# A change to a kernel

A Trainium2 kernel in raw Bass. Each change is traced through the code before it is run; then its result is given, and at the end why.

## The inputs

From the reference program:

~~~python
kernel_name = 'mk_conv_seq_d2_conv_nchw128_r2_a7c1d2'
~~~

The reference program's inputs, by name, type and shape:

~~~text
x: float32 [4, 64, 32, 32]
L0_conv_norm_w: float32 [64]
L0_conv_norm_b: float32 [64]
L0_conv_Wq: float32 [64, 64]
L0_conv_bq: float32 [64]
L0_conv_Wk: float32 [64, 64]
L0_conv_bk: float32 [64]
L0_conv_Wv: float32 [64, 64]
L0_conv_bv: float32 [64]
L0_conv_Wo: float32 [64, 64]
L0_conv_bo: float32 [64]
L1_conv_gamma: float32 [64]
L1_conv_beta: float32 [64]
L1_conv_wq: float32 [64, 64]
L1_conv_bq: float32 [64]
L1_conv_wk: float32 [64, 64]
L1_conv_bk: float32 [64]
L1_conv_wv: float32 [64, 64]
L1_conv_bv: float32 [64]
L1_conv_wo: float32 [64, 64]
L1_conv_bo: float32 [64]
~~~

## The kernel

This version passes the check below. Parts that the changes do not touch are left out, as marked.

~~~python
from contextlib import ExitStack
import concourse.bass as bass
from concourse import mybir
ALU = mybir.AluOpType
ACT = mybir.ActivationFunctionType
AX = mybir.AxisListType
F32 = mybir.dt.float32
F32R = mybir.dt.float32r
P = 128
C = P // 2
WA = WB = 0
WQ, WK = WA, WA + C
NORM_W, NORM_B, BIAS_QK = P, P + 1, P + 2
VAL_T = P + 3
OUT_W = VAL_T + P
BIAS_O, BIAS_V = OUT_W + P, OUT_W + P + 1
LAYER_COLS = OUT_W + P + 2
EPS = (1e-5, 1e-6)
HEAD = 2
LAYERS = 2
RING = 3
CHUNKS = 4
QUARTER = P // 4
NEIGHBOUR = [lane ^ 1 for lane in range(32)]
def attention_pair(nc, x, layer_params, consts, out):
    B, _, HALF = x.shape
    N = 2 * HALF
    TILES = N // P
    UNITS = LAYERS * B
    LAST = UNITS - 1
    SCALE = float(C) ** -0.5
    JS = HALF // P
    POOL_ADDS = TILES - 2
    with ExitStack() as ctx:
        def sb(name, shape, dt=F32):
            return ctx.enter_context(nc.sbuf_tensor(name, shape, dt))
        def psum(name, shape):
            return ctx.enter_context(nc.psum_tensor(name, shape, F32))
        def sem(name):
            return ctx.enter_context(nc.semaphore(name))
        xs = sb("xs", [P, (LAYERS + 1) * B * HALF])
# ... lines 42 to 48 left out
        ones = sb("ones", [P, C])
# ... lines 50 to 68 left out
        neg_max = sb("neg_max", [P, TILES])
        max_cols = sb("max_cols", [P, TILES * C])
        max_rows = sb("max_rows", [TILES, P], F32R)
        probs = [sb(f"probs{t}", [P, N]) for t in range(TILES)]
        prob_sum = [sb(f"prob_sum{b}", [P, N]) for b in range(2)]
        attn = [sb(f"attn{b}", [P, HALF]) for b in range(2)]
        quarter_rden = sb("quarter_rden", [P, HALF // 2])
        rden = sb("rden", [P, HALF])
        ps_scores = [psum(f"ps_scores{b}", [P, N]) for b in range(2)]
        ps_max = psum("ps_max", [P, N])
        ps_attn = psum("ps_attn", [P, HALF])
        ps_misc = psum("ps_misc", [P, HALF])
# ... lines 81 to 86 left out
        wvo_zero = sem("wvo_zero")
        rows_zero = sem("rows_zero")
        cols_zero = sem("cols_zero")
        biases_set = sem("biases_set")
        setup_mm = sem("setup_mm")
        setup_done = sem("setup_done")
        stat_step = sem("stat_step")
# ... lines 94 to 109 left out
        v_copied = sem("v_copied")
        x_biased = sem("x_biased")
# ... lines 112 to 114 left out
        max_done = sem("max_done")
        max_joined = sem("max_joined")
        max_turned = sem("max_turned")
        max_staged = sem("max_staged")
        row_in = [sem(f"row_in{b}") for b in range(2)]
        scores_mm = sem("scores_mm")
        exp_done = sem("exp_done")
        pv_mm = sem("pv_mm")
        first_added = sem("first_added")
        added = sem("added")
        late_added = sem("late_added")
        den_mm = sem("den_mm")
        attn_copied = sem("attn_copied")
        quarter_done = sem("quarter_done")
        rden_in = sem("rden_in")
        rden_done = sem("rden_done")
        normed = sem("normed")
        final_done = sem("final_done")
        stored = sem("stored")
        def slot(unit):
            return slice(unit * HALF, (unit + 1) * HALF)
        def chunk(c):
            return slice(c * HALF // CHUNKS, (c + 1) * HALF // CHUNKS)
        def halves():
            return (slice(0, HALF), slice(HALF, N))
        def ring_count(unit):
            return 32 * (unit // RING + 1)
        def last_row(unit):
            return 32 * (unit // 2) if unit % 2 == 0 else 32 * (unit // 2 + 1)
        def low_count(later, head, unit):
            return (head, unit + 1) if unit < HEAD else (later, unit + 1 - HEAD)
        def quarter(q):
            return slice(q * QUARTER, (q + 1) * QUARTER)
        HI, LO = slice(0, HALF), slice(HALF, N)
        HI_X, LO_X = slice(N, N + HALF), slice(N + HALF, 2 * N)
        LATE = prob_sum[(LAST + 1) % 2]
        EARLY = 4
        block = ctx.enter_context(nc.Block())
        @block.sync
        def _(sp):
            for b in range(B):
                sp.dma_start(xs[:, slot(b)], x[b]).then_inc(x_in[b], 16)
            def swap_hi(u):
                t = keys[u % RING]
                sp.wait_ge(k_hi_done if u else first_k_hi, u if u else 1)
                sp.dma_start(t[0:C, HI_X].bitcast(F32), t[C:P, HI].bitcast(F32)).then_inc(hi_swapped[u % RING], 16)
                sp.dma_start(t[C:P, HI_X].bitcast(F32), t[0:C, HI].bitcast(F32)).then_inc(hi_swapped[u % RING], 16)
            def swap_lo(u):
                t = keys[u % RING]
                sp.wait_ge(*low_count(k_lo_done, head_k_lo, u))
                sp.dma_start(t[0:C, LO_X].bitcast(F32), t[C:P, LO].bitcast(F32)).then_inc(lo_swapped[u % RING], 16)
                sp.dma_start(t[C:P, LO_X].bitcast(F32), t[0:C, LO].bitcast(F32)).then_inc(lo_swapped[u % RING], 16)
            def place_rows(u):
                sp.wait_ge(max_staged, u + 1)
                if u == 1:
                    sp.wait_ge(rows_zero, 1)
                for n in range(2):
                    row = q_row[u % 2][n * C:n * C + 1, :].bitcast(F32).rearrange("p (t n) -> p t n", t=JS)
                    sp.dma_start(row, max_rows[n * JS:(n + 1) * JS, :].bitcast(F32)).then_inc(row_in[u % 2], 16)
            def spread_rden(u):
                sp.wait_ge(quarter_done, 2 * u + 2)
                if u:
                    sp.wait_ge(normed, u)
                for q in (0, 2):
                    for block in (q, q + 1):
                        sp.dma_start(rden[quarter(block), 0:HALF // 2],
                                     quarter_rden[quarter(q), :]).then_inc(rden_in, 16)
            def store(image, parts):
                unit = UNITS - B + image
                for part in range(parts):
                    sp.wait_ge(final_done, unit + 1 + part)
                    cols = slice(part * HALF // parts, (part + 1) * HALF // parts)
                    at = (unit + B) * HALF
                    sp.dma_start(out[image, :, cols], xs[:, at + cols.start:at + cols.stop]).then_inc(stored, 16)
            for u in range(2):
                swap_hi(u)
                swap_lo(u)
            for w in range(UNITS):
                if w:
                    spread_rden(w - 1)
                if w + 2 < UNITS:
                    swap_hi(w + 2)
                    swap_lo(w + 2)
                if w + 1 < UNITS:
                    place_rows(w + 1)
                if w > B:
                    store(w - 1 - B, 1)
            store(B - 1, CHUNKS)
            sp.wait_ge(stored, 16 * (B - 1 + CHUNKS))
        @block.gpsimd
        def _(pool):
            pool.memset(ones[:, :], 1.0).then_inc(ones_set, 1)
            pool.memset(minus_half[:, :], -0.5).then_inc(half_set, 1)
            for n in range(LAYERS):
                pool.memset(wvo[n][:, :], 0.0).then_inc(wvo_zero, 1)
            pool.memset(max_cols[:, :], 0.0).then_inc(cols_zero, 1)
            pool.memset(ones_r[:, :].bitcast(F32), 1.0).then_inc(ones_r_set, 1)
            def root(u):
                pool.wait_ge(var_ready, u + 1)
                if u:
                    pool.wait_ge(gain_ready, u)
                pool.tensor_tensor(rstd[:, :], var_eps[:, :], minus_half[:, :], ALU.pow).then_inc(rstd_ready, 1)
# ... lines 217 to 228 left out
            def add(u, t):
                pool.wait_ge(exp_done, TILES * u + t + 1)
                if t == 2:
                    pool.wait_ge(first_added, u + 1)
                else:
                    pool.wait_ge(added, POOL_ADDS * u + t - 2)
                total = prob_sum[u % 2]
                pool.tensor_tensor(total[:, :], total[:, :], probs[t][:, :], ALU.add).then_inc(added, 1)
            def finish(u):
                a = attn[u % 2]
                pool.wait_ge(rden_in, 128 * (u + 1))
                pool.wait_ge(attn_copied, u + 1)
                pool.tensor_tensor(a[:, :], a[:, :], rden[:, :], ALU.mult).then_inc(normed, 1)
                pool.wait_ge(normed, u + 1)
                pool.wait_ge(x_biased, u + 1)
                pool.tensor_tensor(xs[:, slot(u + B)], a[:, :], xs[:, slot(u)], ALU.add).then_inc(final_done, 1)
            def finish_last(u):
                a = attn[u % 2]
                at = (u + B) * HALF
                pool.wait_ge(attn_copied, u + 1)
                for c in range(CHUNKS):
                    cols = chunk(c)
                    pool.wait_ge(rden_done, c + 1)
                    pool.tensor_tensor(a[:, cols], a[:, cols], rden[:, cols], ALU.mult).then_inc(normed, 1)
                    pool.wait_ge(normed, u + c + 1)
                    pool.tensor_tensor(xs[:, at + cols.start:at + cols.stop], a[:, cols],
                                       xs[:, u * HALF + cols.start:u * HALF + cols.stop],
                                       ALU.add).then_inc(final_done, 1)
            pool.wait_ge(half_set, 1)
            root(0)
            pool.memset(q_row[1][:, :].bitcast(F32), 0.0).then_inc(rows_zero, 1)
            root(1)
            low_parts(0)
            low_parts(1)
            root(2)
            for w in range(UNITS):
                for t in range(2, TILES if w < LAST else EARLY):
                    add(w, t)
                    if t == 4 and w:
                        finish(w - 1)
                    if t == 2 and w == 0:
                        root(3)
                    if t == 5 and B <= w + 3 < UNITS:
                        root(w + 3)
                if w == LAST:
                    finish(w - 1)
            pool.wait_ge(x_biased, UNITS)
            finish_last(LAST)
        @block.scalar
        def _(act):
            act.dma_start(layer[0][:, :], layer_params[0]).then_inc(params_in[0], 16)
# ... lines 280 to 283 left out
            def spread_biases(n):
                act.wait_ge(params_in[n], 16)
                for rows in (slice(0, C), slice(C, P)):
                    act.activation(bias_q[n][rows, :], layer[n][0:C, BIAS_QK:BIAS_QK + 1], ACT.Copy)
                    mm = act.activation(bias_k[n][rows, :], layer[n][C:P, BIAS_QK:BIAS_QK + 1], ACT.Copy)
                mm.then_inc(biases_set, 1)
            def apply_norm(u):
                act.wait_ge(affine_ready, u + 1)
                if u:
                    act.wait_ge(v_mm, u)
                act.activation(h[:, :], xs[:, slot(u)], ACT.Identity, bias=shift[:, u:u + 1],
                               scale=gain[:, u:u + 1]).then_inc(h_ready, 1)
            def high_q(u):
                act.wait_ge(biases_set, u // B + 1)
                act.wait_ge(proj_mm, u + 1)
                act.activation(q_hi[u % RING][:, :], ps_scores[0][:, HI], ACT.Identity,
                               bias=bias_q[u // B][:, :]).then_inc(q_hi_done, 1)
            def high_k(u):
                act.activation(keys[u % RING][:, HI], ps_scores[0][:, LO], ACT.Identity,
                               bias=bias_k[u // B][:, :]).then_inc(k_hi_done, 1)
# ... lines 304 to 315 left out
            def copy_v(u):
                act.wait_ge(v_mm, u + 1)
                act.activation(vals[u % RING][:, :], ps_misc[:, :], ACT.Copy).then_inc(v_copied, 1)
            def bias_x(u):
                act.wait_ge(setup_done, u // B + 1)
                act.wait_ge(h_ready, u + 1)
                act.activation(xs[:, slot(u)], xs[:, slot(u)], ACT.Identity,
                               bias=out_const[u // B][:, :]).then_inc(x_biased, 1)
            def stage_first(u):
                act.wait_ge(max_turned, u + 1)
                act.activation(q_row[u % 2][:, :], ps_misc[:, :], ACT.Copy).then_inc(max_staged, 1)
            def stage_max(u):
                if u > 1:
                    act.wait_ge(row_in[(u - 1) % 2], last_row(u - 1))
                act.wait_ge(max_turned, u + 1)
                act.activation(max_rows[:, :], ps_misc[0:TILES, 0:P], ACT.Copy).then_inc(max_staged, 1)
            def exp(u, t):
                act.wait_ge(scores_mm, TILES * u + t + 1)
                if u:
                    act.wait_ge(pv_mm, TILES * (u - 1) + t + 1)
                    if t < 2:
                        act.wait_ge(first_added, u)
                    else:
                        act.wait_ge(added, POOL_ADDS * (u - 1) + t - 1)
                act.activation(probs[t][:, :], ps_scores[t % 2][:, :], ACT.Exp, scale=SCALE).then_inc(exp_done, 1)
            def copy_attn(u):
                act.wait_ge(pv_mm, TILES * (u + 1))
                if u >= 2:
                    act.wait_ge(final_done, u - 1)
                act.activation(attn[u % 2][:, :], ps_attn[:, :], ACT.Copy).then_inc(attn_copied, 1)
            def spread_rden(u):
                act.wait_ge(quarter_done, 2 * u + 2)
                if u:
                    act.wait_ge(normed, u)
                for q in (1, 3):
                    for block in (q - 1, q):
                        act.dma_start(rden[quarter(block), HALF // 2:HALF],
                                      quarter_rden[quarter(q), :]).then_inc(rden_in, 16)
            apply_norm(0)
            spread_biases(0)
# ... lines 356 to 369 left out
            for w in range(UNITS):
                prep = w + 2 < UNITS
                exp(w, 0)
                exp(w, 1)
                if prep:
                    apply_norm(w + 2)
                if w > 1:
                    copy_attn(w - 1)
                exp(w, 2)
                exp(w, 3)
                if prep:
                    high_q(w + 2)
                    high_k(w + 2)
                    bias_x(w + 2)
                if w:
                    spread_rden(w - 1)
                if prep:
                    copy_v(w + 2)
# ... lines 388 to 391 left out
                exp(w, 6)
                exp(w, 7)
                if w == 0:
                    copy_attn(0)
                    stage_max(1)
            copy_attn(LAST)
        @block.vector
        def _(dve):
            STEPS = 6
            def own_stats(u):
                if u >= B:
                    dve.wait_ge(final_done, u - B + 1)
                else:
                    dve.wait_ge(x_in[u], 16)
                dve.bn_stats(stats[:, 0:6], xs[:, slot(u)]).then_inc(stat_step, 1)
            def group_stats(u):
                base = STEPS * u
                dve.wait_ge(stat_step, base + 1)
                dve.stream_shuffle(stats[:, 6:12], stats[:, 0:6], NEIGHBOUR).then_inc(stat_step, 1)
                dve.wait_ge(stat_step, base + 2)
                dve.tensor_copy(stats[0:C, 12:24], stats[C:P, 0:12]).then_inc(stat_step, 1)
                dve.tensor_copy(stats[C:P, 12:24], stats[0:C, 0:12]).then_inc(stat_step, 1)
                dve.wait_ge(stat_step, base + 4)
                dve.bn_aggr(moments[:, :], stats[:, :]).then_inc(stat_step, 1)
                dve.wait_ge(stat_step, base + 5)
                if u:
                    dve.wait_ge(rstd_ready, u)
                dve.tensor_scalar(var_eps[:, :], moments[:, 1:2], EPS[u // B], None, ALU.add).then_inc(var_ready, 1)
                dve.tensor_scalar(neg_mean[:, :], moments[:, 0:1], -1.0, None, ALU.mult).then_inc(stat_step, 1)
            def affine(u):
                base = STEPS * u
                p = layer[u // B]
                dve.wait_ge(params_in[u // B], 16)
                dve.wait_ge(rstd_ready, u + 1)
                dve.tensor_scalar(gain[:, u:u + 1], rstd[:, :], p[:, NORM_W:NORM_W + 1], None,
                                  ALU.mult).then_inc(gain_ready, 1)
                dve.wait_ge(gain_ready, u + 1)
                dve.wait_ge(stat_step, base + 6)
                dve.tensor_scalar(shift[:, u:u + 1], neg_mean[:, :], gain[:, u:u + 1], p[:, NORM_B:NORM_B + 1],
                                  ALU.mult, ALU.add).then_inc(affine_ready, 1)
# ... lines 432 to 436 left out
            def low_q(u):
                dve.wait_ge(q_hi_done, u + 1)
                dve.scalar_tensor_tensor(out=q_lo[u % RING][:, :], in0=ps_scores[0][:, HI],
                                         scalar=bias_q[u // B][:, :], in1=q_hi[u % RING][:, :].bitcast(F32),
                                         op0=ALU.add, op1=ALU.subtract).then_inc(q_lo_done, 1)
            def low_k(u):
                dve.wait_ge(k_hi_done, u)
                dve.scalar_tensor_tensor(out=keys[u % RING][:, LO], in0=ps_scores[0][:, LO],
                                         scalar=bias_k[u // B][:, :], in1=keys[u % RING][:, HI].bitcast(F32),
                                         op0=ALU.add, op1=ALU.subtract).then_inc(k_lo_done, 1)
            def part(u, m, ps=ps_max):
                crossed, j = divmod(m, JS)
                at = 2 * j + crossed
                dve.wait_ge(max_mm, TILES * u + m + 1)
                dve.tensor_reduce(part_max[u % 2][:, at:at + 2 * JS + 1:2 * JS],
                                  ps[:, :].rearrange("p (g n) -> p g n", g=2), AX.X, ALU.max,
                                  negate=True).then_inc(max_done, 1)
            def join(u, joined):
                dve.wait_ge(max_done, TILES * (u + 1))
                if u > 1:
                    dve.wait_ge(max_turned, u)
                dve.tensor_reduce(joined, part_max[u % 2][:, :].rearrange("p (t s) -> p t s", s=2),
                                  AX.X, ALU.min).then_inc(max_joined, 1)
            def first_add(u):
                dve.wait_ge(exp_done, TILES * u + 2)
                if u >= 2:
                    dve.wait_ge(den_mm, u - 1)
                dve.tensor_tensor(prob_sum[u % 2][:, :], probs[0][:, :], probs[1][:, :],
                                  ALU.add).then_inc(first_added, 1)
            def reciprocal(u, c):
                cols = slice(c * P, (c + 1) * P)
                if c == 0:
                    dve.wait_ge(den_mm, u + 1)
                    if u:
                        dve.wait_ge(rden_in, 128 * u)
                dve.reciprocal(quarter_rden[:, cols], ps_misc[:, cols]).then_inc(quarter_done, 1)
            def setup(n):
                dve.wait_ge(setup_mm, n + 1)
# ... lines 475 to 478 left out
                    dve.tensor_copy(wvo[n][rows, half * C:half * C + C], ps_attn[rows, 0:C])
                dve.tensor_scalar(out_const[n][:, :], ps_attn[:, C:C + 1],
                                  layer[n][:, BIAS_O:BIAS_O + 1], None, ALU.add).then_inc(setup_done, 1)
            def add_late(t):
                dve.wait_ge(exp_done, TILES * LAST + t + 1)
                if t == EARLY + 1:
                    dve.wait_ge(den_mm, LAST)
                    first = probs[EARLY]
                else:
                    dve.wait_ge(late_added, t - EARLY - 1)
                    first = LATE
                dve.tensor_tensor(LATE[:, :], first[:, :], probs[t][:, :], ALU.add).then_inc(late_added, 1)
            own_stats(0)
            group_stats(0)
            affine(0)
# ... lines 494 to 526 left out
            join(1, neg_max[:, :])
            part(2, 0)
            part(2, 1)
            for w in range(1, UNITS):
                prep = w + 2 < UNITS
                nxt = w + 1 < UNITS
                if B <= w + 2 < UNITS:
                    own_stats(w + 2)
                    group_stats(w + 2)
                if nxt:
                    part(w + 1, 2)
                if B <= w + 2 < UNITS:
                    affine(w + 2)
                if nxt:
                    part(w + 1, 3)
                first_add(w)
                if nxt:
                    part(w + 1, 4)
                    part(w + 1, 5)
                reciprocal(w - 1, 0)
                reciprocal(w - 1, 1)
                if prep:
                    low_q(w + 2)
                    low_k(w + 2)
                if nxt:
                    part(w + 1, 6)
                    part(w + 1, 7)
                    join(w + 1, neg_max[:, :])
                if prep:
                    part(w + 2, 0)
                    part(w + 2, 1)
                if w == LAST:
                    for t in range(EARLY + 1, TILES - 1):
                        add_late(t)
            dve.wait_ge(normed, LAST)
            dve.wait_ge(den_mm, UNITS)
            for c in range(CHUNKS):
                dve.reciprocal(rden[:, chunk(c)], ps_misc[:, chunk(c)]).then_inc(rden_done, 1)
        @block.tensor
        def _(pe):
            def keep_warm(times, ps=ps_attn):
                for _ in range(times):
                    pe.matmul(ps[0:C, 2 * P:2 * P + C], ones[:, :], ones[:, :], start=True, stop=True)
            def max_after(parts, u, m):
                pe.wait_ge(max_done, parts)
                partial_max(u, m)
            def project(u):
# ... lines 574 to 581 left out
            def project_v(u):
                for j in range(JS):
                    cols = slice(j * P, (j + 1) * P)
                    mm = pe.matmul(ps_misc[:, cols], h[:, cols], wvo[u // B][:, :], start=True, stop=True)
                mm.then_inc(v_mm, 1)
# ... lines 587 to 597 left out
            def turn_first(u):
                pe.wait_ge(max_joined, u + 1)
                for j in range(JS):
                    cols = slice(j * P, (j + 1) * P)
                    for n in range(2):
                        at = (n * JS + j) * C
                        mm = pe.matmul(ps_misc[n * C:(n + 1) * C, cols], max_cols[:, at:at + C], ident,
                                       start=True, stop=True)
                mm.then_inc(max_turned, 1)
            def turn_max(u):
                pe.wait_ge(max_joined, u + 1)
                pe.transpose(ps_misc[0:TILES, 0:P], neg_max[:, :], ident).then_inc(max_turned, 1)
            def scores(u, t):
                q, ql, k, row = q_hi[u % RING], q_lo[u % RING], keys[u % RING], q_row[u % 2]
                if t == 0:
                    pe.wait_ge(lo_swapped[u % RING], ring_count(u))
                    pe.wait_ge(*low_count(q_lo_done, head_q_lo, u))
                g = TILES * u + t
                if g >= 2:
                    pe.wait_ge(exp_done, g - 1)
                ps = ps_scores[t % 2]
                n, j = divmod(t, JS)
                a, b = (1 - n) * N + j * P, n * N + j * P
                top, low = slice(0, C), slice(C, P)
                left, right = ps[:, HI], ps[:, LO]
                pe.matmul(left, k[top, a:a + P], q[top, :], start=True, stop=False)
                pe.matmul(right, k[low, b:b + P], q[low, :], start=True, stop=False)
                pe.matmul(left, k[top, a:a + P], ql[top, :], start=False, stop=False)
                pe.matmul(right, k[low, b:b + P], ql[low, :], start=False, stop=False)
                pe.matmul(left, k[top, a + HALF:a + HALF + P], q[top, :], start=False, stop=False)
                pe.matmul(right, k[low, b + HALF:b + HALF + P], q[low, :], start=False, stop=False)
                if t == 0:
                    if u:
                        pe.wait_ge(row_in[u % 2], last_row(u))
                    else:
                        pe.wait_ge(max_staged, 1)
                pe.matmul(left, ones_r[top, :], row[top, :], start=False, stop=True)
                pe.matmul(right, ones_r[low, :], row[low, :], start=False, stop=True).then_inc(scores_mm, 1)
            def values(u, t):
                if t == 0:
                    pe.wait_ge(v_copied, u + 1)
                    if u:
                        pe.wait_ge(attn_copied, u)
                pe.wait_ge(exp_done, TILES * u + t + 1)
                n, j = divmod(t, JS)
                v = vals[u % RING][:, j * P + n * C:j * P + n * C + C]
                for half, cols in enumerate(halves()):
                    mm = pe.matmul(ps_attn[half * C:(half + 1) * C, :], v, probs[t][:, cols],
                                   start=(t == 0), stop=(t == TILES - 1))
                mm.then_inc(pv_mm, 1)
            def denominators(u):
                pe.wait_ge(added, POOL_ADDS * (u + 1))
                for q in range(4):
                    mm = pe.matmul(ps_misc[q * QUARTER:(q + 1) * QUARTER, 0:HALF // 2], ones[:, 0:QUARTER],
                                   prob_sum[u % 2][:, q * HALF // 2:(q + 1) * HALF // 2], start=True, stop=True)
                mm.then_inc(den_mm, 1)
            def denominators_last(part):
                if part == 0:
                    pe.wait_ge(quarter_done, 2 * LAST)
                    pe.wait_ge(added, POOL_ADDS * LAST + EARLY - 2)
                elif part == 1:
                    pe.wait_ge(late_added, TILES - EARLY - 2)
                else:
                    pe.wait_ge(exp_done, TILES * UNITS)
                summed = (prob_sum[LAST % 2], LATE, probs[TILES - 1])[part]
                for half, cols in enumerate(halves()):
                    mm = pe.matmul(ps_misc[half * C:(half + 1) * C, :], ones[:, :], summed[:, cols],
                                   start=(part == 0), stop=(part == 2))
                if part == 2:
                    mm.then_inc(den_mm, 1)
            def setup(n):
                p = layer[n]
                pe.wait_ge(params_in[n], 16)
                pe.matmul(ps_attn[:, 0:C], p[0:C, VAL_T:VAL_T + P], p[0:C, OUT_W:OUT_W + C], start=True, stop=True)
                pe.matmul(ps_attn[:, C:C + 1], p[0:C, OUT_W:OUT_W + P], p[0:C, BIAS_V:BIAS_V + 1],
                          start=True, stop=True).then_inc(setup_mm, 1)
            pe.wait_ge(ones_set, 1)
            keep_warm(16, ps_scores[1])
# ... lines 676 to 717 left out
            values(0, 1)
            pe.wait_ge(exp_done, 3)
            project(2)
            max_after(TILES + 3, 1, 3)
            values(0, 2)
            project_v(2)
            values(0, 3)
            max_after(TILES + 4, 1, 4)
            pe.wait_ge(q_lo_done, 1)
            pe.wait_ge(k_lo_done, 1)
            scores(0, 4)
            scores(0, 5)
            max_after(TILES + 5, 1, 5)
            scores(0, 6)
            scores(0, 7)
            max_after(TILES + 6, 1, 6)
            values(0, 4)
            values(0, 5)
            max_after(TILES + 7, 1, 7)
            values(0, 6)
            values(0, 7)
            pe.wait_ge(v_copied, 3)
            turn_max(1)
            max_after(2 * TILES, 2, 0)
            max_after(2 * TILES + 1, 2, 1)
            for w in range(1, UNITS):
                prep = w + 2 < UNITS
                nxt = w + 1 < UNITS
                def next_max(m):
                    if m < TILES and nxt:
                        max_after(TILES * (w + 1) + m, w + 1, m)
                    elif m >= TILES and prep:
                        max_after(TILES * (w + 2) + m - TILES, w + 2, m - TILES)
                next_max(2)
                scores(w, 0)
# ... lines 753 to 760 left out
                next_max(5)
                pe.wait_ge(max_staged, w + 1)
                denominators(w - 1)
                if prep:
# ... lines 765 to 768 left out
                if prep:
                    pe.wait_ge(quarter_done, 2 * w)
                    project_v(w + 2)
                next_max(6)
# ... lines 773 to 778 left out
                values(w, 2)
                values(w, 3)
                next_max(8)
                if nxt:
                    if prep:
                        pe.wait_ge(v_copied, w + 3)
                    else:
                        pe.wait_ge(quarter_done, 2 * w)
                    turn_max(w + 1)
                scores(w, 6)
                scores(w, 7)
                next_max(9)
                values(w, 4)
                values(w, 5)
            denominators_last(0)
            values(LAST, 6)
            denominators_last(1)
            denominators_last(2)
            values(LAST, 7)
def pack_layer(np, wq, wk, bq, bk, v_rows, o_cols, bv, bo, norm_w, norm_b):
    C = wq.shape[0]
    p = np.zeros((P, LAYER_COLS), wq.dtype)
    for half, at in enumerate((WA, WB)):
# ... lines 802 to 812 left out
def kernel(**inputs):
# ... lines 814 to 818 left out
    B, C, H, W = x.shape
    half = H * W // 2
# ... lines 821 to 834 left out
    aps = [nc.dram_tensor(k, v.shape, F32, kind="ExternalInput").ap() for k, v in arrays.items()]
    out = nc.dram_tensor("out_dram", xh.shape, F32, kind="ExternalOutput").ap()
# ... lines 837 to 841 left out
~~~

## The check

Each version is built for the chip and then run in the instruction-level simulator with its race detector on. The run must end, and the outputs must be finite and agree with the reference within bounds. A version can fail by a data race, a semaphore race, a deadlock, NaN or inf, wrong values, a read of memory that it has not written, or a refusal by the build. The simulator fills memory that was never written with NaN and refuses most reads of bytes that still belong to an earlier tile. The race detector takes semaphore waits and drains, with what follows from them, as order. Queue order serves between TensorE's matmuls and transposes, except in the row-tile case below; on another engine it does not order a compute instruction's write after an earlier compute instruction's read, whatever the distance. It also counts as data races, when nothing orders them, two engines on one PSUM bank and 32-partition quadrant, reads included; two matmuls from different row tiles of one tiling mode into one bank and quadrant; and two Pool instructions in which different Q7 cores both read or both write the same 16 partitions, the cores being counted from each operand's start partition. A wait on an engine's compute instruction covers its earlier compute instructions. Most reads of SBUF or PSUM bytes last written under another tensor's name are refused, padding included.

## Change 1, to the kernel above

~~~diff
--- before.py
+++ after.py
@@ -19,7 +19,6 @@
 HEAD = 2
 LAYERS = 2
 RING = 3
-CHUNKS = 4
 QUARTER = P // 4
 NEIGHBOUR = [lane ^ 1 for lane in range(32)]
 def attention_pair(nc, x, layer_params, consts, out):
@@ -31,6 +30,7 @@
     SCALE = float(C) ** -0.5
     JS = HALF // P
     POOL_ADDS = TILES - 2
+    TAIL_ADDS = (4, 2)
     with ExitStack() as ctx:
         def sb(name, shape, dt=F32):
             return ctx.enter_context(nc.sbuf_tensor(name, shape, dt))
@@ -72,6 +72,8 @@
         probs = [sb(f"probs{t}", [P, N]) for t in range(TILES)]
         prob_sum = [sb(f"prob_sum{b}", [P, N]) for b in range(2)]
         attn = [sb(f"attn{b}", [P, HALF]) for b in range(2)]
+        late_sum = sb("late_sum", [P, N])
+        pick = sb("pick", [P, 4 * C])
         quarter_rden = sb("quarter_rden", [P, HALF // 2])
         rden = sb("rden", [P, HALF])
         ps_scores = [psum(f"ps_scores{b}", [P, N]) for b in range(2)]
@@ -87,6 +89,8 @@
         wvo_zero = sem("wvo_zero")
         rows_zero = sem("rows_zero")
         cols_zero = sem("cols_zero")
+        pick_zero = sem("pick_zero")
+        pick_set = sem("pick_set")
         biases_set = sem("biases_set")
         setup_mm = sem("setup_mm")
         setup_done = sem("setup_done")
@@ -122,19 +126,23 @@
         pv_mm = sem("pv_mm")
         first_added = sem("first_added")
         added = sem("added")
+        tail_paired = sem("tail_paired")
+        tail_added = sem("tail_added")
         late_added = sem("late_added")
         den_mm = sem("den_mm")
         attn_copied = sem("attn_copied")
         quarter_done = sem("quarter_done")
         rden_in = sem("rden_in")
-        rden_done = sem("rden_done")
+        last_spread = sem("last_spread")
+        last_rden = sem("last_rden")
         normed = sem("normed")
         final_done = sem("final_done")
+        tail_normed = sem("tail_normed")
+        tail_final = sem("tail_final")
+        last_half = sem("last_half")
         stored = sem("stored")
         def slot(unit):
             return slice(unit * HALF, (unit + 1) * HALF)
-        def chunk(c):
-            return slice(c * HALF // CHUNKS, (c + 1) * HALF // CHUNKS)
         def halves():
             return (slice(0, HALF), slice(HALF, N))
         def ring_count(unit):
@@ -147,8 +155,13 @@
             return slice(q * QUARTER, (q + 1) * QUARTER)
         HI, LO = slice(0, HALF), slice(HALF, N)
         HI_X, LO_X = slice(N, N + HALF), slice(N + HALF, 2 * N)
-        LATE = prob_sum[(LAST + 1) % 2]
         EARLY = 4
+        def pool_adds(unit):
+            return POOL_ADDS if unit < LAST - 1 else TAIL_ADDS[unit - LAST + 1]
+        def added_count(unit, t):
+            return POOL_ADDS * min(unit, LAST - 1) + (TAIL_ADDS[0] if unit == LAST else 0) + t - 1
+        def scores_buffer(unit, t):
+            return ps_scores[t % 2] if unit < LAST else (ps_scores[0], ps_scores[1], ps_max)[t % 3]
         block = ctx.enter_context(nc.Block())
         @block.sync
         def _(sp):
@@ -173,19 +186,30 @@
                     sp.dma_start(row, max_rows[n * JS:(n + 1) * JS, :].bitcast(F32)).then_inc(row_in[u % 2], 16)
             def spread_rden(u):
                 sp.wait_ge(quarter_done, 2 * u + 2)
-                if u:
+                if u == LAST - 1:
+                    sp.wait_ge(tail_normed, 1)
+                elif u:
                     sp.wait_ge(normed, u)
                 for q in (0, 2):
                     for block in (q, q + 1):
                         sp.dma_start(rden[quarter(block), 0:HALF // 2],
                                      quarter_rden[quarter(q), :]).then_inc(rden_in, 16)
-            def store(image, parts):
+                if u == LAST - 1:
+                    for q in (1, 3):
+                        for block in (q - 1, q):
+                            sp.dma_start(rden[quarter(block), HALF // 2:HALF],
+                                         quarter_rden[quarter(q), :]).then_inc(rden_in, 16)
+            def store(image):
                 unit = UNITS - B + image
-                for part in range(parts):
-                    sp.wait_ge(final_done, unit + 1 + part)
-                    cols = slice(part * HALF // parts, (part + 1) * HALF // parts)
-                    at = (unit + B) * HALF
-                    sp.dma_start(out[image, :, cols], xs[:, at + cols.start:at + cols.stop]).then_inc(stored, 16)
+                if unit < LAST - 2:
+                    sp.wait_ge(final_done, unit + 1)
+                else:
+                    sp.wait_ge(tail_final, unit - LAST + 3)
+                sp.dma_start(out[image], xs[:, slot(unit + B)]).then_inc(stored, 16)
+            def store_last():
+                at = (LAST + B) * HALF
+                sp.wait_ge(last_half, 1)
+                sp.dma_start(out[B - 1, :, 0:HALF // 2], xs[:, at:at + HALF // 2]).then_inc(stored, 16)
             for u in range(2):
                 swap_hi(u)
                 swap_lo(u)
@@ -198,9 +222,9 @@
                 if w + 1 < UNITS:
                     place_rows(w + 1)
                 if w > B:
-                    store(w - 1 - B, 1)
-            store(B - 1, CHUNKS)
-            sp.wait_ge(stored, 16 * (B - 1 + CHUNKS))
+                    store(w - 1 - B)
+            store_last()
+            sp.wait_ge(stored, 16 * (B + 1))
         @block.gpsimd
         def _(pool):
             pool.memset(ones[:, :], 1.0).then_inc(ones_set, 1)
@@ -209,6 +233,7 @@
                 pool.memset(wvo[n][:, :], 0.0).then_inc(wvo_zero, 1)
             pool.memset(max_cols[:, :], 0.0).then_inc(cols_zero, 1)
             pool.memset(ones_r[:, :].bitcast(F32), 1.0).then_inc(ones_r_set, 1)
+            pool.memset(pick[:, :], 0.0).then_inc(pick_zero, 1)
             def root(u):
                 pool.wait_ge(var_ready, u + 1)
                 if u:
@@ -231,7 +256,7 @@
                 if t == 2:
                     pool.wait_ge(first_added, u + 1)
                 else:
-                    pool.wait_ge(added, POOL_ADDS * u + t - 2)
+                    pool.wait_ge(added, added_count(u, t - 1))
                 total = prob_sum[u % 2]
                 pool.tensor_tensor(total[:, :], total[:, :], probs[t][:, :], ALU.add).then_inc(added, 1)
             def finish(u):
@@ -242,18 +267,16 @@
                 pool.wait_ge(normed, u + 1)
                 pool.wait_ge(x_biased, u + 1)
                 pool.tensor_tensor(xs[:, slot(u + B)], a[:, :], xs[:, slot(u)], ALU.add).then_inc(final_done, 1)
-            def finish_last(u):
-                a = attn[u % 2]
-                at = (u + B) * HALF
-                pool.wait_ge(attn_copied, u + 1)
-                for c in range(CHUNKS):
-                    cols = chunk(c)
-                    pool.wait_ge(rden_done, c + 1)
-                    pool.tensor_tensor(a[:, cols], a[:, cols], rden[:, cols], ALU.mult).then_inc(normed, 1)
-                    pool.wait_ge(normed, u + c + 1)
-                    pool.tensor_tensor(xs[:, at + cols.start:at + cols.stop], a[:, cols],
-                                       xs[:, u * HALF + cols.start:u * HALF + cols.stop],
-                                       ALU.add).then_inc(final_done, 1)
+            def finish_last_half():
+                a, at = attn[LAST % 2], (LAST + B) * HALF
+                pool.wait_ge(x_biased, UNITS)
+                pool.wait_ge(tail_normed, 3)
+                pool.tensor_tensor(xs[:, at:at + HALF // 2], a[:, 0:HALF // 2],
+                                   xs[:, LAST * HALF:LAST * HALF + HALF // 2], ALU.add).then_inc(last_half, 1)
+            pool.wait_ge(pick_zero, 1)
+            for q in range(4):
+                pool.memset(pick[q * QUARTER:q * QUARTER + 1, q * C:(q + 1) * C], 1.0).then_inc(pick_set, 1)
+            pool.wait_ge(pick_set, 4)
             pool.wait_ge(half_set, 1)
             root(0)
             pool.memset(q_row[1][:, :].bitcast(F32), 0.0).then_inc(rows_zero, 1)
@@ -262,18 +285,15 @@
             low_parts(1)
             root(2)
             for w in range(UNITS):
-                for t in range(2, TILES if w < LAST else EARLY):
+                for t in range(2, 2 + pool_adds(w)):
                     add(w, t)
-                    if t == 4 and w:
+                    if t == 4 and 0 < w < LAST - 1:
                         finish(w - 1)
                     if t == 2 and w == 0:
                         root(3)
                     if t == 5 and B <= w + 3 < UNITS:
                         root(w + 3)
-                if w == LAST:
-                    finish(w - 1)
-            pool.wait_ge(x_biased, UNITS)
-            finish_last(LAST)
+            finish_last_half()
         @block.scalar
         def _(act):
             act.dma_start(layer[0][:, :], layer_params[0]).then_inc(params_in[0], 16)
@@ -335,13 +355,18 @@
                     act.wait_ge(pv_mm, TILES * (u - 1) + t + 1)
                     if t < 2:
                         act.wait_ge(first_added, u)
+                    elif t < 2 + pool_adds(u - 1):
+                        act.wait_ge(added, added_count(u - 1, t))
                     else:
-                        act.wait_ge(added, POOL_ADDS * (u - 1) + t - 1)
-                act.activation(probs[t][:, :], ps_scores[t % 2][:, :], ACT.Exp, scale=SCALE).then_inc(exp_done, 1)
+                        act.wait_ge(tail_paired, 1)
+                act.activation(probs[t][:, :], scores_buffer(u, t)[:, :], ACT.Exp, scale=SCALE).then_inc(exp_done, 1)
             def copy_attn(u):
                 act.wait_ge(pv_mm, TILES * (u + 1))
                 if u >= 2:
-                    act.wait_ge(final_done, u - 1)
+                    if u < LAST:
+                        act.wait_ge(final_done, u - 1)
+                    else:
+                        act.wait_ge(tail_final, 1)
                 act.activation(attn[u % 2][:, :], ps_attn[:, :], ACT.Copy).then_inc(attn_copied, 1)
             def spread_rden(u):
                 act.wait_ge(quarter_done, 2 * u + 2)
@@ -373,15 +398,17 @@
                 exp(w, 1)
                 if prep:
                     apply_norm(w + 2)
-                if w > 1:
+                if 1 < w < LAST:
                     copy_attn(w - 1)
                 exp(w, 2)
+                if w == LAST:
+                    copy_attn(w - 1)
                 exp(w, 3)
                 if prep:
                     high_q(w + 2)
                     high_k(w + 2)
                     bias_x(w + 2)
-                if w:
+                if 0 < w < LAST:
                     spread_rden(w - 1)
                 if prep:
                     copy_v(w + 2)
@@ -392,9 +419,18 @@
                 exp(w, 6)
                 exp(w, 7)
                 if w == 0:
+                    stage_max(1)
                     copy_attn(0)
-                    stage_max(1)
-            copy_attn(LAST)
+            for c in range(2):
+                act.wait_ge(last_spread, c + 1)
+                if c == 0:
+                    act.wait_ge(tail_normed, 2)
+                act.activation(rden[:, :].rearrange("p (k n) -> p k n", k=2)[:, :, c * P:(c + 1) * P],
+                               ps_max[:, c * HALF:c * HALF + 2 * P].rearrange("p (k n) -> p k n", k=2),
+                               ACT.Copy).then_inc(last_rden, 1)
+            at = (LAST + B) * HALF
+            act.wait_ge(tail_final, 3)
+            act.dma_start(out[B - 1, :, HALF // 2:HALF], xs[:, at + HALF // 2:at + HALF]).then_inc(stored, 16)
         @block.vector
         def _(dve):
             STEPS = 6
@@ -479,15 +515,44 @@
                     dve.tensor_copy(wvo[n][rows, half * C:half * C + C], ps_attn[rows, 0:C])
                 dve.tensor_scalar(out_const[n][:, :], ps_attn[:, C:C + 1],
                                   layer[n][:, BIAS_O:BIAS_O + 1], None, ALU.add).then_inc(setup_done, 1)
+            def pair_tail(u):
+                dve.wait_ge(exp_done, TILES * (u + 1))
+                dve.tensor_tensor(late_sum[:, :], probs[TILES - 2][:, :], probs[TILES - 1][:, :],
+                                  ALU.add).then_inc(tail_paired, 1)
+            def add_tail(u):
+                total = prob_sum[u % 2]
+                dve.wait_ge(tail_paired, 1)
+                dve.wait_ge(added, added_count(u, 1 + TAIL_ADDS[0]))
+                dve.tensor_tensor(total[:, :], total[:, :], late_sum[:, :], ALU.add).then_inc(tail_added, 1)
             def add_late(t):
                 dve.wait_ge(exp_done, TILES * LAST + t + 1)
                 if t == EARLY + 1:
-                    dve.wait_ge(den_mm, LAST)
+                    dve.wait_ge(tail_added, 1)
                     first = probs[EARLY]
                 else:
                     dve.wait_ge(late_added, t - EARLY - 1)
-                    first = LATE
-                dve.tensor_tensor(LATE[:, :], first[:, :], probs[t][:, :], ALU.add).then_inc(late_added, 1)
+                    first = late_sum
+                dve.tensor_tensor(late_sum[:, :], first[:, :], probs[t][:, :], ALU.add).then_inc(late_added, 1)
+            def finish_tail(u):
+                a, n = attn[u % 2], u - LAST + 3
+                dve.wait_ge(rden_in, 128 * (u + 1))
+                dve.wait_ge(attn_copied, u + 1)
+                dve.tensor_tensor(a[:, :], a[:, :], rden[:, :], ALU.mult).then_inc(tail_normed, 1)
+                dve.wait_ge(tail_normed, n)
+                dve.wait_ge(x_biased, u + 1)
+                dve.tensor_tensor(xs[:, slot(u + B)], a[:, :], xs[:, slot(u)], ALU.add).then_inc(tail_final, 1)
+            def finish_last():
+                a, at = attn[LAST % 2], (LAST + B) * HALF
+                dve.wait_ge(last_rden, 2)
+                dve.wait_ge(tail_final, 1)
+                dve.wait_ge(pv_mm, TILES * UNITS)
+                for c in range(2):
+                    cols = slice(c * HALF // 2, (c + 1) * HALF // 2)
+                    dve.tensor_tensor(a[:, cols], ps_attn[:, cols], rden[:, cols], ALU.mult).then_inc(tail_normed, 1)
+                dve.wait_ge(tail_normed, 4)
+                dve.wait_ge(x_biased, UNITS)
+                dve.tensor_tensor(xs[:, at + HALF // 2:at + HALF], a[:, HALF // 2:HALF],
+                                  xs[:, LAST * HALF + HALF // 2:(LAST + 1) * HALF], ALU.add).then_inc(tail_final, 1)
             own_stats(0)
             group_stats(0)
             affine(0)
@@ -527,41 +592,41 @@
             join(1, neg_max[:, :])
             part(2, 0)
             part(2, 1)
-            for w in range(1, UNITS):
+            for w in range(1, LAST):
                 prep = w + 2 < UNITS
-                nxt = w + 1 < UNITS
                 if B <= w + 2 < UNITS:
                     own_stats(w + 2)
                     group_stats(w + 2)
-                if nxt:
-                    part(w + 1, 2)
+                part(w + 1, 2)
                 if B <= w + 2 < UNITS:
                     affine(w + 2)
-                if nxt:
-                    part(w + 1, 3)
+                part(w + 1, 3)
                 first_add(w)
-                if nxt:
-                    part(w + 1, 4)
-                    part(w + 1, 5)
+                part(w + 1, 4)
+                part(w + 1, 5)
                 reciprocal(w - 1, 0)
                 reciprocal(w - 1, 1)
                 if prep:
                     low_q(w + 2)
                     low_k(w + 2)
-                if nxt:
-                    part(w + 1, 6)
-                    part(w + 1, 7)
-                    join(w + 1, neg_max[:, :])
+                part(w + 1, 6)
+                part(w + 1, 7)
+                join(w + 1, neg_max[:, :])
                 if prep:
                     part(w + 2, 0)
                     part(w + 2, 1)
-                if w == LAST:
-                    for t in range(EARLY + 1, TILES - 1):
-                        add_late(t)
-            dve.wait_ge(normed, LAST)
-            dve.wait_ge(den_mm, UNITS)
-            for c in range(CHUNKS):
-                dve.reciprocal(rden[:, chunk(c)], ps_misc[:, chunk(c)]).then_inc(rden_done, 1)
+            finish_tail(LAST - 2)
+            pair_tail(LAST - 1)
+            add_tail(LAST - 1)
+            first_add(LAST)
+            reciprocal(LAST - 1, 0)
+            reciprocal(LAST - 1, 1)
+            add_late(EARLY + 1)
+            add_late(EARLY + 2)
+            finish_tail(LAST - 1)
+            reciprocal(LAST, 0)
+            reciprocal(LAST, 1)
+            finish_last()
         @block.tensor
         def _(pe):
             def keep_warm(times, ps=ps_attn):
@@ -613,9 +678,13 @@
                     pe.wait_ge(lo_swapped[u % RING], ring_count(u))
                     pe.wait_ge(*low_count(q_lo_done, head_q_lo, u))
                 g = TILES * u + t
-                if g >= 2:
+                if u == LAST and t == 2:
+                    pe.wait_ge(max_done, TILES * UNITS)
+                elif u == LAST and t > 2:
+                    pe.wait_ge(exp_done, g - 2)
+                elif g >= 2:
                     pe.wait_ge(exp_done, g - 1)
-                ps = ps_scores[t % 2]
+                ps = scores_buffer(u, t)
                 n, j = divmod(t, JS)
                 a, b = (1 - n) * N + j * P, n * N + j * P
                 top, low = slice(0, C), slice(C, P)
@@ -645,26 +714,36 @@
                     mm = pe.matmul(ps_attn[half * C:(half + 1) * C, :], v, probs[t][:, cols],
                                    start=(t == 0), stop=(t == TILES - 1))
                 mm.then_inc(pv_mm, 1)
+            def quarter_sums(summed, start, stop):
+                for q in range(4):
+                    mm = pe.matmul(ps_misc[quarter(q), 0:HALF // 2], ones[:, 0:QUARTER],
+                                   summed[:, q * HALF // 2:(q + 1) * HALF // 2], start=start, stop=stop)
+                return mm
             def denominators(u):
-                pe.wait_ge(added, POOL_ADDS * (u + 1))
-                for q in range(4):
-                    mm = pe.matmul(ps_misc[q * QUARTER:(q + 1) * QUARTER, 0:HALF // 2], ones[:, 0:QUARTER],
-                                   prob_sum[u % 2][:, q * HALF // 2:(q + 1) * HALF // 2], start=True, stop=True)
-                mm.then_inc(den_mm, 1)
-            def denominators_last(part):
-                if part == 0:
-                    pe.wait_ge(quarter_done, 2 * LAST)
-                    pe.wait_ge(added, POOL_ADDS * LAST + EARLY - 2)
-                elif part == 1:
-                    pe.wait_ge(late_added, TILES - EARLY - 2)
+                if u == LAST - 1:
+                    pe.wait_ge(tail_added, 1)
                 else:
-                    pe.wait_ge(exp_done, TILES * UNITS)
-                summed = (prob_sum[LAST % 2], LATE, probs[TILES - 1])[part]
-                for half, cols in enumerate(halves()):
-                    mm = pe.matmul(ps_misc[half * C:(half + 1) * C, :], ones[:, :], summed[:, cols],
-                                   start=(part == 0), stop=(part == 2))
-                if part == 2:
-                    mm.then_inc(den_mm, 1)
+                    pe.wait_ge(added, POOL_ADDS * (u + 1))
+                quarter_sums(prob_sum[u % 2], True, True).then_inc(den_mm, 1)
+            def denominators_last():
+                pe.wait_ge(quarter_done, 2 * LAST)
+                pe.wait_ge(added, added_count(LAST, EARLY - 1))
+                quarter_sums(prob_sum[LAST % 2], True, False)
+                pe.wait_ge(late_added, TILES - EARLY - 2)
+                quarter_sums(late_sum, False, False)
+                pe.wait_ge(exp_done, TILES * UNITS)
+                quarter_sums(probs[TILES - 1], False, True).then_inc(den_mm, 1)
+            def spread_last(c):
+                if c == 0:
+                    pe.wait_ge(pick_set, 4)
+                pe.wait_ge(quarter_done, 2 * LAST + c + 1)
+                for k in range(2):
+                    for n in range(2):
+                        q = 2 * n + k
+                        mm = pe.matmul(ps_max[n * C:(n + 1) * C, c * HALF + k * P:c * HALF + (k + 1) * P],
+                                       pick[:, q * C:(q + 1) * C], quarter_rden[:, c * P:(c + 1) * P],
+                                       start=True, stop=True)
+                mm.then_inc(last_spread, 1)
             def setup(n):
                 p = layer[n]
                 pe.wait_ge(params_in[n], 16)
@@ -720,33 +799,32 @@
             project(2)
             max_after(TILES + 3, 1, 3)
             values(0, 2)
+            max_after(TILES + 4, 1, 4)
             project_v(2)
             values(0, 3)
-            max_after(TILES + 4, 1, 4)
             pe.wait_ge(q_lo_done, 1)
             pe.wait_ge(k_lo_done, 1)
+            max_after(TILES + 5, 1, 5)
             scores(0, 4)
             scores(0, 5)
-            max_after(TILES + 5, 1, 5)
+            max_after(TILES + 6, 1, 6)
             scores(0, 6)
             scores(0, 7)
-            max_after(TILES + 6, 1, 6)
+            max_after(TILES + 7, 1, 7)
             values(0, 4)
             values(0, 5)
-            max_after(TILES + 7, 1, 7)
+            max_after(2 * TILES, 2, 0)
+            pe.wait_ge(v_copied, 3)
+            turn_max(1)
             values(0, 6)
             values(0, 7)
-            pe.wait_ge(v_copied, 3)
-            turn_max(1)
-            max_after(2 * TILES, 2, 0)
             max_after(2 * TILES + 1, 2, 1)
-            for w in range(1, UNITS):
+            for w in range(1, LAST):
                 prep = w + 2 < UNITS
-                nxt = w + 1 < UNITS
                 def next_max(m):
-                    if m < TILES and nxt:
+                    if m < TILES:
                         max_after(TILES * (w + 1) + m, w + 1, m)
-                    elif m >= TILES and prep:
+                    elif prep:
                         max_after(TILES * (w + 2) + m - TILES, w + 2, m - TILES)
                 next_max(2)
                 scores(w, 0)
@@ -779,21 +857,38 @@
                 values(w, 2)
                 values(w, 3)
                 next_max(8)
-                if nxt:
-                    if prep:
-                        pe.wait_ge(v_copied, w + 3)
-                    else:
-                        pe.wait_ge(quarter_done, 2 * w)
-                    turn_max(w + 1)
+                if prep:
+                    pe.wait_ge(v_copied, w + 3)
+                else:
+                    pe.wait_ge(quarter_done, 2 * w)
+                turn_max(w + 1)
                 scores(w, 6)
                 scores(w, 7)
                 next_max(9)
                 values(w, 4)
                 values(w, 5)
-            denominators_last(0)
+            scores(LAST, 0)
+            scores(LAST, 1)
+            scores(LAST, 2)
+            values(LAST - 1, 6)
+            values(LAST - 1, 7)
+            pe.wait_ge(max_staged, UNITS)
+            denominators(LAST - 1)
+            scores(LAST, 3)
+            scores(LAST, 4)
+            scores(LAST, 5)
+            values(LAST, 0)
+            values(LAST, 1)
+            scores(LAST, 6)
+            scores(LAST, 7)
+            values(LAST, 2)
+            values(LAST, 3)
+            denominators_last()
+            values(LAST, 4)
+            values(LAST, 5)
+            spread_last(0)
             values(LAST, 6)
-            denominators_last(1)
-            denominators_last(2)
+            spread_last(1)
             values(LAST, 7)
 def pack_layer(np, wq, wk, bq, bk, v_rows, o_cols, bv, bo, norm_w, norm_b):
     C = wq.shape[0]
~~~

### Trace

**Step 1. Hunks in order.**
- `CHUNKS` goes; `TAIL_ADDS = (4, 2)` arrives.
- New SBUF: `late_sum` [P, N] and `pick` [P, 4C].
- New semaphores: `pick_zero`, `pick_set`, `tail_paired`, `tail_added`, `last_spread`, `last_rden`, `tail_normed`, `tail_final`, `last_half`. `rden_done` goes.
- New helpers: `pool_adds`, `added_count`, `scores_buffer`, which lets the last unit use `ps_max` as a third score buffer.
- SP: `spread_rden(LAST-1)` does all eight DMAs; stores are recounted; the last store is split with ACT.
- Pool: builds `pick`, adds less in the last two units, finishes only units up to LAST-2 exclusive, plus half of the last.
- ACT: new waits in `exp`, `copy_attn` moved or dropped, and `stage_max(1)` before `copy_attn(0)`. It copies `ps_max` to `rden` and issues one store.
- DVE: `pair_tail`, `add_tail`, `add_late` on `late_sum`, `finish_tail`, `finish_last`; the loop ends before LAST.
- PE: `quarter_sums`, `spread_last`, reordered unit 0, unrolled last unit.

**Step 2. Constants.** The four roots before any finish, and `B <= w + 3` first true at w=1, fit only B=4, so UNITS=8 and LAST=7. TILES=8 follows from stages 6 and 7 and the tile-8 `next_max`, so N=1024 and HALF=512. PSUM is 2+2+2+1+1=8 banks, unchanged. SBUF grows by 5 KiB per partition, a small amount.

**Step 3. Are the `added` counts right?** Pool adds 6 for units 0 to 5, 4 for unit 6, 2 for unit 7. `added_count(6,2)`=37, `(6,5)`=40, `(7,2)`=41, `(7,3)`=42. Add(7,3) waits 41; `add_tail(6)` waits `added_count(6,5)`=40; `denominators_last` waits 42. For `exp(7,t)`: t=2 to 5 wait 37 to 40, the reads of unit 6's `probs[t]`; t=6 and 7 wait `tail_paired`, set by the read of `probs[6]` and `probs[7]`. All agree. A middle trip, exp(3,4), waits 6*2+3=15, equal to the old 6*2+4-1.

**Step 4. Are the sums complete and ordered?** Unit 6: `first_add` (0,1), Pool (2 to 5), `late_sum` (6,7), then `tail_added`. Unit 7: `prob_sum[1]` holds 0 to 3, `late_sum` 4 to 6, `probs[7]` alone. `first_add(7)` waits `den_mm` 6, after `denominators(5)` read `prob_sum[1]`. `add_late(5)` rewrites `late_sum` after `tail_added` 1; `add_late(6)` waits `late_added` 1; PE waits 2. Nothing is missing or doubled.

**Step 5. Last-unit score buffers.** t=0 and 1 wait `exp_done` 55 and 56, the last readers of both score buffers. t=2 takes `ps_max` and waits `max_done` 64, the last `part(7,7)` read. t=3 waits 57 (exp(7,0)), t=5 waits 59 (exp(7,2)), t=7 waits 61 (exp(7,4)). Each is the reader of the buffer three tiles before, and `exp` reads through the same function. The top and low row tiles write separate 512-column banks. The bodies of `partial_max` are left out, but its results in `ps_max` were all read before t=2.

**Step 6. Can the tail deadlock?** PE's `scores(7,2)` needs parts issued in w=6, and DVE runs them before `finish_tail(5)`. ACT's `copy_attn(6)` after exp(7,2) needs `pv_mm` 56; PE issues `values(6,7)` right after `scores(7,2)`. `denominators(6)` needs `tail_added`, which needs `exp_done` 56 and `added` 40, both from unit 6. `finish_tail(5)` needs `rden_in` 768 and `attn_copied` 6, supplied in w=6 by SP, ACT and `copy_attn(5)`. SP's `store(1)` waits `tail_final` 1, which DVE gives without unit 7's scores. `spread_rden(6)` needs `quarter_done` 14 after `denominators(6)`. `exp(7,6)` needs `tail_paired`, already earlier on DVE. `values(7,0)` needs `attn_copied` 7, before exp(7,3). No cycle.

**Step 7. Unit 0 reordering.** PE's `max_after(13)` now precedes `scores(0,4)`, and `max_after(16)` with `turn_max(1)` precede `values(0,6)`. They wait for DVE parts whose order sits in lines left out; printed bodies such as `first_add(0)` (`exp_done` 2) need no later PE work. `join(1)` is followed by `part(2,0)`, matching `turn_max(1)` before `max_after(17)`. ACT runs `stage_max(1)` then `copy_attn(0)`, in the PE order of `turn_max(1)` then `values(0,7)`. `ps_misc` is guarded by `v_copied` 3 and then `max_staged` 2. Nothing printed blocks.

**Step 8. `rden` and `attn` reuse.** `spread_rden(5)` waits `normed` 5, the last Pool finish. `spread_rden(6)` waits `tail_normed` 1, after `finish_tail(5)` read `rden`. SP's eight DMAs add 128, so `rden_in` reaches 896 only when all have landed, as the Trainium skill requires of full DMA counts. `copy_attn(6)` waits `final_done` 5, after `finish(4)` used `attn[0]`. `copy_attn(7)` is gone; `finish_last` writes `attn[1]` after `tail_final` 1. ACT overwrites `rden` after `tail_normed` 2, the read by `finish_tail(6)`. All closed.

**Step 9. Denominator broadcast.** `quarter_sums` opens one group per 32-partition quadrant of `ps_misc`. Is one group's start clearing another's bits? The Trainium skill's PSUM page clears bits by bank and quadrant, and each quarter owns its quadrant, so no. `reciprocal(7,c)` fills `quarter_rden` columns c*128 on all partitions. `pick` block q has 1.0 only in partition 32q, so its product broadcasts quarter q to 64 rows. q=2n+k sends half n's quarter k to `ps_max` column c*512+k*128. ACT reads that as (k,128) and writes `rden` at k*256+c*128, which is the right column.

**Step 10. Ordering of that path.** `ps_max` was last read by exp(7,5); PE has already waited `exp_done` 64. c=0 and c=1 lie in separate banks, so ACT reading bank 0 while PE writes bank 1 is no collision. `quarter_done` 15 and 16 guard each half. `pick` is zeroed, `pick_zero` is waited on before the single-row writes from shifted cores, and those four write different partition groups; PE waits `pick_set` 4.

**Step 11. Last finish and stores.** `finish_last` waits `last_rden` 2 and `pv_mm` 64, then reads one PSUM input and one SBUF input, which is legal for VectorE. `tail_normed` reaches 3 and 4; Pool reads the first half after 3, DVE the second after 4. Stores: units 4 (`final_done` 5), 5 and 6 (`tail_final` 1, 2), and two halves (`last_half` 1, `tail_final` 3). Five DMAs make 80 = 16*(B+1), waited by SP.

**Step 12. Weighing.** No printed line yields a fault. The riskiest access is `spread_last` writing `ps_max` after its use as a score buffer, closed by `pe.wait_ge(exp_done, TILES * UNITS)`. The remaining doubt is the unprinted lines, including any that use the removed `nxt`. The forecast is a pass.

Verdict before the run: it passes the check (chance of passing: 86 in 100).

### Result

The version passed the check. It also gave the right result on a Trainium2 chip.

## Why change 1 passed

A near version failed with a data race:

~~~text
PsumBankConflict: PSUM bank conflict (core 0): Activation READ(ps_max) and the earlier PE WRITE(ps_max) both use PSUM bank 4, partitions 0-31, and nothing orders them: the earlier instruction is PE instruction #946 and engine Activation is only synchronized with PE instructions through #941.
Prior Instruction I-2536 :  PE Matmult out=[dt.float32@ps_max_set+384:[[1024, 64], [1, 128]]] in=[dt.float32@quarter_rden_set+128:[[256, 128], [1, 128]], dt.float32@pick_set+64:[[256, 128], [1, 64]]] start_tensor_calc=True stop_tensor_calc=True tile_size=(128, 64) tile_position=(0, 0) 
[cut]
~~~

From that version to this one:

~~~diff
--- before.py
+++ after.py
@@ -163,6 +163,4 @@
         def scores_buffer(unit, t):
             return ps_scores[t % 2] if unit < LAST else (ps_scores[0], ps_scores[1], ps_max)[t % 3]
-        def quarter_cols(tile, c):
-            return tile[:, :].rearrange("p (k n) -> p k n", k=2)[:, :, c * P:(c + 1) * P]
         block = ctx.enter_context(nc.Block())
         @block.sync
@@ -428,5 +426,7 @@
                 if c == 0:
                     act.wait_ge(tail_normed, 2)
-                act.activation(quarter_cols(rden, c), quarter_cols(ps_max[:, HI], c), ACT.Copy).then_inc(last_rden, 1)
+                act.activation(rden[:, :].rearrange("p (k n) -> p k n", k=2)[:, :, c * P:(c + 1) * P],
+                               ps_max[:, c * HALF:c * HALF + 2 * P].rearrange("p (k n) -> p k n", k=2),
+                               ACT.Copy).then_inc(last_rden, 1)
             at = (LAST + B) * HALF
             act.wait_ge(tail_final, 3)
@@ -741,5 +741,5 @@
                     for n in range(2):
                         q = 2 * n + k
-                        mm = pe.matmul(ps_max[n * C:(n + 1) * C, k * HALF // 2 + c * P:k * HALF // 2 + (c + 1) * P],
+                        mm = pe.matmul(ps_max[n * C:(n + 1) * C, c * HALF + k * P:c * HALF + (k + 1) * P],
                                        pick[:, q * C:(q + 1) * C], quarter_rden[:, c * P:(c + 1) * P],
                                        start=True, stop=True)
~~~

The easiest place to break is the overlap of ACT with PE in `spread_last`. After `spread_last(0)` ACT needs only `last_spread` 1 and `tail_normed` 2 to read `ps_max`, while PE goes on to `spread_last(1)`. No wait orders that read against PE's second set of writes.

What keeps it right is the column `c * HALF + k * P`. With HALF=512 fp32, c=0 uses columns 0 to 255 and c=1 uses 512 to 767. A 2 KiB bank holds 512 fp32, so the two rounds lie in different banks. ACT reads the same place with `ps_max[:, c * HALF:c * HALF + 2 * P]`.

The near version put both rounds in `ps_max[:, HI]`, at `k * HALF // 2 + c * P`. Its message names the write at `ps_max_set+384` with `pick_set+64` and `quarter_rden_set+128`: k=1, c=1, q=1, so n=0. Activation was synchronized only through #941, and #946 is a later write into bank 4, partitions 0-31. The columns ACT read for c=0 (likely the pair) were disjoint from it, 0 to 127 and 256 to 383, but the bank was shared.

The deciding rule, in the message and on the Trainium skill's PSUM page, is that two engines must be ordered per bank and quadrant, not per address.

The trace in hindsight. The forecast was right. Step 10 decided it: "c=0 and c=1 lie in separate banks, so ACT reading bank 0 while PE writes bank 1 is no collision", counting the banks within `ps_max`. Step 9 supplies the column arithmetic. Step 12 ranks the reuse of `ps_max` after `exp(7,5)` as riskiest; that is closed by `exp_done` 64, but the near version's failure lay in step 10's place. Steps 5 and 7 rested partly on left-out lines (`partial_max`, the DVE order in unit 0), and step 12 left open a use of the removed `nxt`. The pass settles these for the simulator and the build; the right result on the chip is one run there.

To carry over. When a change lets one engine read part of a PSUM tensor while TensorE still writes another part, compute the bank and 32-partition quadrant of both accesses; disjoint columns in one bank are not enough without a wait.
